# A change to a kernel

A Trainium2 kernel in raw Bass. Each change is traced through the code before it is run; then its result is given, and at the end why.

## The inputs

From the reference program:

~~~python
kernel_name = 'mk_vit_tower_cls_d1_tok_img1024_r4_7c8c5a'
~~~

The reference program's inputs, by name, type and shape:

~~~text
x: float32 [8, 64, 256, 4]
cls_tok: float32 [1, 1, 256]
L0_tok_Wq_w: float32 [64, 64]
L0_tok_Wq_b: float32 [64]
L0_tok_Wk_w: float32 [64, 64]
L0_tok_Wk_b: float32 [64]
L0_tok_Wv_w: float32 [64, 64]
L0_tok_Wv_b: float32 [64]
L0_tok_w_bias: float32 [256, 256]
L0_tok_out_w: float32 [256, 256]
L0_tok_out_b: float32 [256]
L0_tok_ln_g: float32 [256]
L0_tok_ln_b: float32 [256]
L0_tok_local_mask: bool [256, 256]
L0_attn_Wq: float32 [256, 256]
L0_attn_Wk: float32 [256, 256]
L0_attn_Wv: float32 [256, 256]
L0_attn_Wb: float32 [16, 256]
L0_attn_Wo: float32 [256, 256]
L0_attn_conv_q: float32 [256, 4]
L0_attn_conv_k: float32 [256, 4]
L0_attn_conv_v: float32 [256, 4]
L0_attn_o_norm_w: float32 [16]
L0_ffn_Wg: float32 [8, 256]
L0_ffn_W1: float32 [8, 512, 256]
L0_ffn_W2: float32 [8, 512, 256]
L0_ffn_W3: float32 [8, 256, 512]
~~~

## The kernel

This version passes the check below. Parts that the changes do not touch are left out, as marked.

~~~python
from contextlib import ExitStack
import concourse.bass as bass
from concourse import mybir
F32 = mybir.dt.float32
I32 = mybir.dt.int32
U32 = mybir.dt.uint32
BF16 = mybir.dt.bfloat16
U8 = mybir.dt.uint8
ALU = mybir.AluOpType
ACT = mybir.ActivationFunctionType
AX = mybir.AxisListType.X
ds = bass.ds
P = 128
B, F, L, H, D = 8, 64, 256, 4, 64
C = H * F
T = L + 1
NH, HD = 16, C // 16
TAPS = 4
RING = 16
PART = RING // 2
E, FF, TOPK = 8, 512, 2
CJ = C // P
FJ = FF // P
TT = L // P
NTILE = B * TT + 1
PAIRS = B * T * TOPK
NT = (PAIRS + E * (P - 1)) // P
WORK = 5360 + HD * T
ROW = C + 2
REGION = B * T + P
EPS_LN = 1e-5
EPS = 1e-6
SEED = 0x5F3759DF
PEEL = 4
MID = T // 2
REST = 175
class Steps:
    def __init__(self, eng, sem):
        self.eng, self.sem, self.base, self.n = eng, sem, 0, 0
    def mark(self, ins):
        ins.then_inc(self.sem, 1)
        self.n += 1
        return self.base + self.n
    def link(self, ins):
        self.eng.wait_ge(self.sem, self.mark(ins))
    def turn(self, base, i, per):
        self.base, self.n = base + i * per, 0
class Batch:
    def __init__(self, n, half, slot):
        self.n, self.half, self.slot = n, half, slot
def pair(i):
    return Batch(2 * i + 2, i + 1, 0), Batch(2 * i + 3, i + 1, 1), Batch(2 * i + 1, i, 1)
def around(i):
    return [Batch(2 * i + k, i + k // 2, k % 2) for k in range(2, 6)]
def six(i):
    return [Batch(4 * i + k, 2 * i + k // 2, k % 2) for k in range(3, 9)]
def fixed(n):
    return Batch(n, n // 2, n % 2)
def vit_block(nc, x_ch, x_tok, cls_tok, tWq, tWk, tWv, tbq, tbk, tbv, w_bias, mask, out_w, out_b, ln_g, ln_b,
              aWq, aWk, aWv, aWb, aWo, conv_q, conv_k, conv_v, o_norm, Wg, W1, W2, W3, out):
    with ExitStack() as ctx:
        def sb(name, shape, dt=F32):
            return ctx.enter_context(nc.sbuf_tensor(name, shape, dt))
        def sem(name):
            return ctx.enter_context(nc.semaphore(name))
        expert_in = nc.dram_tensor("expert_in", [E * REGION, ROW], F32).ap()
        pair_out = nc.dram_tensor("pair_out", [TOPK * (NTILE * P + 1), C], F32).ap()
        ident = sb("ident", [P, P])
        ones = sb("ones", [P, P])
        before = sb("before", [P, P])
# ... lines 71 to 78 left out
        outb = sb("outb", [P, C])
        lng = sb("lng", [P, C])
        lnb = sb("lnb", [P, C])
        wqkv = sb("wqkv", [P, 3, CJ, C])
        wb = sb("wb", [P, CJ, NH])
        wo = sb("wo", [P, CJ, C])
        taps = sb("taps", [P, 3, CJ, TAPS])
        onw = sb("onw", [P, 1])
        wg = sb("wg", [P, CJ, E])
        w1 = sb("w1", [P, E, CJ, FF])
        w2 = sb("w2", [P, E, CJ, FF])
        h = sb("h", [P, NTILE, C])
        big = sb("big", [P, NTILE * ROW])
        x1T = big[:, 0:CJ * B * T].rearrange("p (j b t) -> p j b t", j=CJ, b=B)
        squares = big[:, 0:HD * T].rearrange("p (d t) -> p d t", d=HD)
        nbk = squares
        x2 = big[:, :].rearrange("p (n c) -> p n c", c=ROW)
        kq = sb("kq", [P, 2, HD, T])
        w3 = kq[:, :, :, :].rearrange("p w d t -> p (w d t)")[:, 0:E * FJ * C].rearrange(
            "p (e j c) -> p e j c", e=E, j=FJ)
        betaL = sb("betaL", [P, T])
        nbeta = sb("nbeta", [P, T])
        eps_q = sb("eps_q", [P, T])
        sumsq = sb("sumsq", [P, T])
        root = sb("root", [P, T])
        roott = sb("roott", [P, T])
        work = sb("work", [P, WORK])
        def cut(at, shape):
            n = 1
            for s in shape:
                n *= s
            names = "abcd"[:len(shape)]
            v = work[:, at:at + n]
            if len(shape) == 1:
                return v
            return v.rearrange("p (%s) -> p %s" % (" ".join(names), " ".join(names)),
                               **{k: s for k, s in zip(names, shape)})
        spare = w2[:, :, :, :].rearrange("p e c f -> p (e c f)")
        def lent(at, shape):
            n = 1
            for s in shape:
                n *= s
            names = "abcd"[:len(shape)]
            return spare[:, at:at + n].rearrange("p (%s) -> p %s" % (" ".join(names), " ".join(names)),
                                                 **{k: s for k, s in zip(names, shape)})
        xtok = lent(0, [2, TT, C])
        kvb = lent(1024, [2, CJ, L])
        ekv = lent(2048, [2, 2, 2, C])
        eq = lent(4096, [CJ, L])
        yT = lent(4608, [2, CJ, L])
        den1 = lent(5632, [CJ, L])
        hs = lent(6144, [TT, C])
        x1 = lent(6656, [2, TT, C])
        x1c = lent(7680, [C])
        pre = cut(0, [6, T + TAPS - 1])
        conv = cut(1560, [6, T])
        act_ = [sumsq, eps_q] + [cut(3102 + n * T, [T]) for n in range(4)]
        bet = [root, roott]
        xT = cut(4130, [2, CJ, L])
        squares_q = cut(0, [HD, T])
        vL = cut(WORK - HD * T, [HD, T])
        qS = cut(0, [RING, HD, HD])
        prod = cut(4096, [2, HD, HD + 1])
        outer = cut(4640, [HD, HD])
        S = cut(4896, [HD, HD])
        u = cut(5152, [HD])
        pairs = wqkv[:, 0:2, :, :].rearrange("p w j (m d) -> p (w j m d)", d=HD)[:, 0:PART * HD * 8].rearrange(
            "p (t m d) -> p t m d", t=PART, m=HD)
        fours = wqkv[:, 2, :, :].rearrange("p j c -> p (j c)").rearrange("p (t m d) -> p t m d", t=PART, m=HD)
        eights = outw[:, 0, :].rearrange("p (t m d) -> p t m d", t=PART, m=HD)
        oT = cut(0, [2, CJ, T])
        oTc = cut(1100, [CJ, B])
        x2T = cut(2048, [CJ, TT, P])
        zero_rows = outw[:, :, :].rearrange("p j c -> p (j c)")[:, 0:ROW]
        xs = cut(4096, [2, ROW])
        xsT = cut(4612, [2, C])
        hid = cut(5124, [2, FF])
        sil = cut(6148, [FF])
        hidT = cut(6660, [2, FF])
        ys = cut(7684, [2, C])
        got = cut(0, [NTILE, TOPK, C])
        stats = sb("stats", [P, 2, 2, 6])
        mv = sb("mv", [P, 2, TT, 2])
        rstd = sb("rstd", [P, 2, TT])
        newv = sb("newv", [P, TT])
        newt = sb("newt", [P, TT])
        var_eps = sb("var_eps", [P, 2, TT])
        refined = sb("refined", [P, 2, TT])
        eps_ln = sb("eps_ln", [P, 1])
        cst = sb("cst", [P, 10])
        top = sb("top", [P, NTILE, 8])
        topi = sb("topi", [P, NTILE, 8], U32)
        topf = sb("topf", [P, NTILE, TOPK])
        iota_e = sb("iota_e", [P, E])
        iota_t = sb("iota_t", [P, NT])
        hot = sb("hot", [P, TOPK, NTILE, E])
        hots = sb("hots", [P, 2, TT, E], BF16)
        before16 = sb("before16", [P, P], BF16)
        ones16 = sb("ones16", [P, P], BF16)
        region = sb("region", [P, E])
        token2 = sb("token2", [P, NTILE])
        tot = sb("tot", [P, B + 2, E])
        count = sb("count", [P, E])
        ntile_f = sb("ntile_f", [P, E])
        start = sb("start", [P, E + 1])
        place = sb("place", [P, TT, E])
        pick = sb("pick", [P, TOPK, TT, E])
        slotf = sb("slotf", [P, TOPK, TT])
        slot = sb("slot", [P, TOPK, NTILE], U32)
        zslot = sb("zslot", [P, E], I32)
        gate = sb("gate", [P, TOPK, NTILE])
        gexp = sb("gexp", [P, NTILE])
        cmp = sb("cmp", [P, NT, E])
        full = sb("full", [P, E, NT])
        tile_row = sb("tile_row", [P, NT, E])
        sel = sb("sel", [P, NT, E])
        row_f = sb("row_f", [P, NT])
        row_i = sb("row_i", [P, NT], I32)
        other = sb("other", [P, 2])
        pair_id = sb("pair_id", [P, 2], U32)
        etab_f = sb("etab_f", [P, NT])
        etab = sb("etab", [P, NT], I32)
        ps = ctx.enter_context(nc.psum_tensor("ps", [P, 8, 512], F32))
        kvp = [ps[:, n, :].rearrange("p (j c) -> p j c", j=CJ) for n in range(2)]
        qp = ps[:, 2, :].rearrange("p (j l) -> p j l", j=CJ)
        ndp = [ps[:, 3 + n, :].rearrange("p (w l) -> p w l", w=2) for n in range(2)]
        outp = ps[:, 5, :].rearrange("p (t c) -> p t c", t=TT)
        trp = ps[:, 5, :].rearrange("p (j t) -> p j t", j=CJ)
        clp = ps[:, 7, 0:CJ * B].rearrange("p (j b) -> p j b", j=CJ)
        ld_first = sem("ld_first")
        ld_small = sem("ld_small")
        ld_attn = sem("ld_attn")
        ld_ffn = sem("ld_ffn")
        ld_down = sem("ld_down")
        zslot_ready = sem("zslot_ready")
        zeroed = sem("zeroed")
        near_step = sem("near_step")
        near_ready = sem("near_ready")
        place_ready = sem("place_ready")
        other_ready = sem("other_ready")
        pair_ready = sem("pair_ready")
        x_loaded = [sem(f"x_loaded{s}") for s in range(2)]
        pool_const = sem("pool_const")
        blocks0 = sem("blocks0")
        ew_ready = sem("ew_ready")
        wm_ready = sem("wm_ready")
        xb_ready = sem("xb_ready")
        kv_ready = sem("kv_ready")
        q_ready = sem("q_ready")
        kvb_ready = sem("kvb_ready")
        ek_ready = sem("ek_ready")
        ekv_ready = sem("ekv_ready")
        eq_ready = sem("eq_ready")
        nd_ready = sem("nd_ready")
        y_ready = sem("y_ready")
        h_ready = sem("h_ready")
        h_taken = sem("h_taken")
        x1_ready = sem("x1_ready")
        tr_ready = sem("tr_ready")
        x1T_ready = sem("x1T_ready")
        c_ready = sem("c_ready")
        qkv_ready = sem("qkv_ready")
        taken = sem("taken")
        pad_ready = sem("pad_ready")
        conv_ready = sem("conv_ready")
        act_ready = sem("act_ready")
        relay = [sem(f"relay{n}") for n in range(6)]
        brelay = [sem(f"brelay{s}") for s in range(2)]
        sq_ready = sem("sq_ready")
        norm_step = sem("norm_step")
        sum_ready = sem("sum_ready")
        root_near = sem("root_near")
        root_ready = sem("root_ready")
        var_ready = sem("var_ready")
        rstd_ready = sem("rstd_ready")
        beta_exp = sem("beta_exp")
        beta_ready = sem("beta_ready")
        nbeta_ready = sem("nbeta_ready")
        rest_ready = sem("rest_ready")
        scan_ready = sem("scan_ready")
        scan_step = sem("scan_step")
        bv_put = sem("bv_put")
        q_read = sem("q_read")
        summed = sem("summed")
        o_sq = sem("o_sq")
        o_done = sem("o_done")
        o_ready = sem("o_ready")
        wo_ready = sem("wo_ready")
        oT_loaded = [sem(f"oT_loaded{s}") for s in range(2)]
        oc_ready = sem("oc_ready")
        p_ready = sem("p_ready")
        x2_ready = sem("x2_ready")
        t2_ready = sem("t2_ready")
        x2T_ready = sem("x2T_ready")
        sc_ready = sem("sc_ready")
        sc_taken = sem("sc_taken")
        hot_ready = sem("hot_ready")
        rank_ready = sem("rank_ready")
        gd_ready = sem("gd_ready")
        ge_ready = sem("ge_ready")
        slot_ready = sem("slot_ready")
        etab_ready = sem("etab_ready")
        scattered = sem("scattered")
        xs_loaded = [sem(f"xs_loaded{s}") for s in range(2)]
        xst_ready = sem("xst_ready")
        xsT_ready = sem("xsT_ready")
        up_ready = sem("up_ready")
        gt_ready = sem("gt_ready")
        sil_ready = sem("sil_ready")
        hid_ready = sem("hid_ready")
        ht_ready = sem("ht_ready")
        hidT_ready = sem("hidT_ready")
        y2_ready = sem("y2_ready")
        ys_ready = sem("ys_ready")
        ys_stored = [sem(f"ys_stored{s}") for s in range(2)]
# ... lines 294 to 297 left out
        stored = sem("stored")
        dve_step = sem("dve_step")
        act_step = sem("act_step")
        pool_step = sem("pool_step")
# ... lines 302 to 325 left out
        N_FIRST, N_SMALL, N_ATTN = 16 * len(first_loads), 16 * len(plain_loads), 16 * len(attn_loads)
        ffn_loads = []
        for e in range(E):
            ffn_loads += [(w1[:, e, :, :], W1[e].rearrange("(a p) f -> p a f", p=P)),
                          (w2[:, e, :, :], W2[e].rearrange("(a p) f -> p a f", p=P))]
        N_FFN = 16 * len(ffn_loads)
        def ge(eng, s, v):
            if not (isinstance(v, int) and v <= 0):
                eng.wait_ge(s, v)
        def apart(eng, s, v):
            if not isinstance(v, int):
                v = eng.to_reg(v)
                eng.wait_ge(ld_small, N_SMALL)
            eng.wait_ge(s, v)
# ... lines 340 to 342 left out
            def load_x(b):
                sp.dma_start(xT[:, b.slot, :, :], x_ch[ds(b.n, 1), :, :].rearrange("o (a p) l -> p (o a) l", p=P)
                             ).then_inc(x_loaded[b.slot], 16)
                sp.dma_start(xtok[:, b.slot, :, :], x_tok[ds(b.n, 1), :, :].rearrange("o (a p) c -> p (o a) c", p=P)
                             ).then_inc(x_loaded[b.slot], 16)
# ... lines 348 to 356 left out
            def reload_x(b):
                ge(sp, q_ready, b.n - 1)
                ge(sp, h_taken, b.n - 1)
                load_x(b)
# ... lines 361 to 396 left out
            def load_tile(j):
                row = sp.value_load(row_i[0:1, ds(j.n, 1)], min_val=0, max_val=E * REGION - P)
                sp.dma_start(xs[:, j.slot, :], expert_in[ds(row, P), :]).then_inc(xs_loaded[j.slot], 16)
# ... lines 400 to 424 left out
        def _(pool):
# ... lines 426 to 447 left out
            def newton(y, v, t, ready):
                st.link(nc.gpsimd.tensor_tensor(t, y, y, ALU.mult))
                step = st.mark(nc.gpsimd.tensor_tensor(t, v, t, ALU.mult))
                apart(pool, pool_step, step)
                st.link(nc.gpsimd.tensor_scalar(t, t, -0.5, 1.5, ALU.mult, ALU.add))
                nc.gpsimd.tensor_tensor(y, y, t, ALU.mult).then_inc(ready, 1)
# ... lines 454 to 468 left out
            def mix(b):
                pool.wait_ge(x_loaded[b.slot], 32 * b.half + 32)
                nc.gpsimd.tensor_tensor(xtok[:, b.slot, :, :], xtok[:, b.slot, :, :],
                                        outb[:, :].unsqueeze(1).to_broadcast([P, TT, C]),
                                        ALU.add).then_inc(xb_ready, 1)
                for lt in range(2):
                    pool.wait_ge(ek_ready, 2 * b.n + (lt + 1))
                    nc.gpsimd.tensor_tensor(
                        ekv[:, b.slot, lt, 0, :].rearrange("p (j c) -> p j c", j=CJ),
                        ekv[:, b.slot, lt, 1, :].rearrange("p (j c) -> p j c", j=CJ),
                        kvb[:, lt, :, P:2 * P], ALU.mult).then_inc(ekv_ready, 1)
            def turn(b, prev):
                if b is not None:
                    mix(b)
                if prev is not None:
                    rsqrt(2 * prev.n + 1)
                    rsqrt(2 * prev.n + 2)
# ... lines 486 to 509 left out
            G = nc.gpsimd.tensor_tensor
            def read_S(t, n):
                apart(pool, scan_step, 8 * t + 8)
                q_t = kq[:, 1, :, ds(t, 1)].rearrange("p d o -> p (o d)")
                G(qS[:, n % RING, :, :], S, q_t.unsqueeze(1).to_broadcast([P, HD, HD]), ALU.mult).then_inc(q_read, 1)
# ... lines 515 to 561 left out
                        for k in range(TOPK):
                            nc.gpsimd.indirect_dma_start(
                                out=expert_in, out_offset=bass.IndirectOffsetOnAxis(ap=slot[0:rows, k, n:n + 1], axis=0),
                                in_=x2[0:rows, n, :], in_offset=None).then_inc(scattered, 16)
            def results_out(j):
                ge(pool, ys_stored[1 - j.slot], 16 * (j.half + j.slot))
                apart(pool, ys_ready, j.n + 1)
                nc.gpsimd.indirect_dma_start(
                    out=pair_out, out_offset=bass.IndirectOffsetOnAxis(ap=pair_id[:, j.slot:j.slot + 1], axis=0),
                    in_=ys[:, j.slot, :], in_offset=None).then_inc(ys_stored[j.slot], 16)
            results_out(fixed(0))
            results_out(fixed(1))
            with pool.Fori(0, (NT - 2) // 2) as i:
                for j in pair(i)[:2]:
                    results_out(j)
            for b in range(1, B, 2):
                pool.wait_ge(share_ready, b + 1)
                pool.wait_ge(half_ready, 2 * b + 2)
                nc.gpsimd.tensor_tensor(h[:, 2 * b:2 * b + 2, :], h[:, 2 * b:2 * b + 2, :],
                                        got[:, 2 * b:2 * b + 2, 1, :], ALU.add).then_inc(fin_ready[1], 1)
        @block.scalar
        def _(act):
            def near_root(n):
                act.wait_ge(norm_step, n + 1)
                nc.scalar.activation(root[:, :], sumsq[:, :], ACT.Ln).then_inc(act_step, 1)
                act.wait_ge(act_step, n + 2)
                nc.scalar.activation(root[:, :], root[:, :], ACT.Exp, scale=-0.5).then_inc(root_near, 1)
            act.wait_ge(ld_first, N_FIRST)
            nc.scalar.mul(neg_bq[:, :], neg_bq[:, :], -1.0).then_inc(act_step, 1)
            act.wait_ge(act_step, 1)
            def mix_front(b):
                for lt in range(2):
                    act.wait_ge(kvb_ready, 2 * b.n + (lt + 1))
                    ge(act, nd_ready, 2 * b.n - 2)
                    nc.scalar.activation(ekv[:, b.slot, lt, 1, :].rearrange("p (j c) -> p j c", j=CJ),
                                         kvb[:, lt, :, 0:P], ACT.Exp).then_inc(ek_ready, 1)
                act.wait_ge(q_ready, b.n + 1)
                ge(act, y_ready, b.n)
                nc.scalar.activation(eq[:, :, :], qp, ACT.Exp, bias=neg_bq[:, 0:1], scale=-1.0).then_inc(eq_ready, 1)
            def mix_back(b):
                act.wait_ge(tr_ready, b.n + 1)
                nc.scalar.copy(x1T[:, :, ds(b.n, 1), 1:T].rearrange("p j o t -> p j (o t)"), trp
                               ).then_inc(x1T_ready, 1)
            def unit_in(b, n):
                w, m = n // 2, n % 2
                act.wait_ge(qkv_ready, 7 * b.n + (n + 1))
                ge(act, conv_ready, 6 * b.n + (n - 5))
                bank = ps[:, 6 + (b.slot + n) % 2, 0:T]
                nc.scalar.copy(pre[:, n, TAPS - 1:], bank)
                ge(act, act_ready, 6 * b.n + (n - 5))
                nc.scalar.mul(conv[:, n, :], bank, taps[:, w, m, 3:4]).then_inc(taken, 1)
            def unit_out(b, n):
                act.wait_ge(conv_ready, 6 * b.n + (n + 1))
                ge(act, relay[n], 16 * b.n)
                nc.scalar.activation(act_[n][:, :], conv[:, n, :], ACT.Silu).then_inc(act_ready, 1)
            def beta_out(b):
                act.wait_ge(qkv_ready, 7 * b.n + 7)
                ge(act, brelay[b.slot], 16 * b.half)
                nc.scalar.copy(bet[b.slot][0:NH, :], ps[0:NH, 6 + b.slot, 0:T]).then_inc(taken, 1)
            def turn(b, prev, old):
                if old is not None:
                    for n in range(3):
                        unit_in(old, n)
                if b is not None:
                    mix_front(b)
                if old is not None:
                    for n in range(3, 6):
                        unit_in(old, n)
                    beta_out(old)
                    for n in range(6):
                        unit_out(old, n)
                if prev is not None:
                    mix_back(prev)
            act.wait_ge(pad_ready, 1)
            turn(fixed(0), None, None)
            act.wait_ge(wm_ready, 1)
            nc.scalar.activation(ew[:, :, :], ew[:, :, :], ACT.Exp).then_inc(ew_ready, 1)
            act.wait_ge(c_ready, 2)
            nc.scalar.copy(x1T[:, :, :, 0], clp).then_inc(x1T_ready, 1)
            turn(fixed(1), fixed(0), None)
            for n in range(2, PEEL):
                turn(fixed(n), fixed(n - 1), fixed(n - 2))
            with act.Fori(0, (B - PEEL) // 2) as i:
                older, prev, one, two = around(i)
                turn(one, prev, older)
                turn(two, one, prev)
            turn(None, fixed(B - 1), fixed(B - 2))
            turn(None, None, fixed(B - 1))
            for n in range(2):
                act.wait_ge(relay[n], 16 * B)
            nc.scalar.activation(squares[:, :, 0:MID], kq[:, 0, :, 0:MID], ACT.Square).then_inc(sq_ready, 1)
            for s in range(2):
                act.wait_ge(brelay[s], 16 * (B // 2))
            nc.scalar.activation(betaL[:, :], betaL[:, :], ACT.Exp, scale=-1.0).then_inc(beta_exp, 1)
            for n in range(2, 6):
                act.wait_ge(relay[n], 16 * B)
            nc.scalar.activation(squares_q, kq[:, 1, :, :], ACT.Square).then_inc(sq_ready, 1)
            near_root(0)
            act.wait_ge(beta_ready, 1)
            def put_v(t, n):
                ge(act, scan_step, 8 * t - 12 if n >= 2 else 0)
                nc.scalar.activation(prod[:, n % 2, :, HD:HD + 1], vL[:, :, ds(t, 1)], ACT.Copy,
                                     scale=betaL[:, ds(t, 1)]).then_inc(bv_put, 1)
            put_v(0, 0)
            put_v(1, 1)
            with act.Fori(0, (T - 2) // 2) as i:
                for n in (2, 3):
                    put_v(i * 2 + n, n)
            put_v(T - 1, 2)
            early = T - 1 - 2 * PART
            act.wait_ge(summed, early)
            nc.scalar.activation(squares[:, :, 0:early], kq[:, 1, :, 0:early], ACT.Square).then_inc(o_sq, 1)
            act.wait_ge(o_done, 2)
            act.wait_ge(summed, T - 1 - PART)
            nc.scalar.activation(squares[:, :, early:], kq[:, 1, :, early:], ACT.Square).then_inc(o_sq, 1)
            near_root(1)
            def near_rsqrt(b):
                rows, w = (P, TT) if b < B else (B, 1)
                act.wait_ge(var_ready, 2 * B + 2 + b)
                y = rstd[0:rows, b % 2, 0:w]
                nc.scalar.activation(y, mv[0:rows, b % 2, 0:w, 1], ACT.Ln, bias=eps_ln[0:rows, 0:1]
                                     ).then_inc(near_step, 1)
                act.wait_ge(near_step, b + 1)
                nc.scalar.activation(y, y, ACT.Exp, scale=-0.5).then_inc(near_ready, 1)
            near_rsqrt(0)
            for n in range(B + 1):
# ... lines 688 to 696 left out
            act.wait_ge(gd_ready, 1)
            nc.scalar.activation(gexp[:, :], gexp[:, :], ACT.Exp).then_inc(ge_ready, 1)
            def transposed_in(j):
                act.wait_ge(xst_ready, j.n + 1)
                ge(act, gt_ready, j.n - 1)
                nc.scalar.copy(xsT[:, j.slot, :], ps[:, 4, 0:C]).then_inc(xsT_ready, 1)
            def silu(j):
                act.wait_ge(up_ready, j.n + 1)
                ge(act, hid_ready, j.n)
                nc.scalar.activation(sil, ps[:, j.slot, :], ACT.Silu).then_inc(sil_ready, 1)
            def transposed_hidden(j):
                act.wait_ge(ht_ready, j.n + 1)
                ge(act, y2_ready, j.n - 1)
                nc.scalar.copy(hidT[:, j.slot, :], ps[:, 5, :]).then_inc(hidT_ready, 1)
            def result(j):
                act.wait_ge(y2_ready, j.n + 1)
                ge(act, ys_stored[j.slot], 16 * j.half)
                nc.scalar.copy(ys[:, j.slot, :], ps[:, 6, 0:C]).then_inc(ys_ready, 1)
            def turn(j, last, coming):
                silu(j)
                if last is not None:
                    transposed_hidden(last)
                if coming is not None:
                    transposed_in(coming)
                if last is not None:
                    result(last)
            transposed_in(fixed(0))
            turn(fixed(0), None, fixed(1))
            for n in range(1, 4):
                turn(fixed(n), fixed(n - 1), fixed(n + 1))
            with act.Fori(0, (NT - 8) // 4) as i:
                tiles = six(i)
                for k in range(1, 5):
                    turn(tiles[k], tiles[k - 1], tiles[k + 1])
            for n in range(NT - 4, NT):
                turn(fixed(n), fixed(n - 1), fixed(n + 1) if n < NT - 1 else None)
            transposed_hidden(fixed(NT - 1))
            result(fixed(NT - 1))
            for b in range(B + 1):
                rows, w = (P, TT) if b < B else (B, 1)
                act.wait_ge(got_loaded[b], 16)
                for n in range(2 * b, 2 * b + w):
                    last = nc.scalar.mul(got[0:rows, n, 1, :], got[0:rows, n, 1, :], gate[0:rows, 1, n:n + 1])
                last.then_inc(share_ready, 1)
        @block.vector
        def _(dve):
            st = Steps(dve, dve_step)
            V = nc.vector
            def variance(src, n, rows=P, s=0):
                for t in range(n):
                    last = st.mark(V.bn_stats(stats[0:rows, 0, t, :], src(t)))
                apart(dve, dve_step, last)
                for t in range(n):
                    last = V.bn_aggr(mv[0:rows, s, t, :], stats[0:rows, 0, t, :])
                    if t < n - 1:
                        st.mark(last)
                last.then_inc(var_ready, 1)
            def normed(number, dst, src, n, rows=P, s=0):
                if number is not None:
                    dve.wait_ge(rstd_ready, number + 1)
                for t in range(n):
                    last = V.tensor_scalar(dst(t), src(t), mv[0:rows, s, t, 0:1], rstd[0:rows, s, t:t + 1],
                                           ALU.subtract, ALU.mult)
                return last
            V.memset(pre[:, :, 0:TAPS - 1], 0.0).then_inc(pad_ready, 1)
            dve.wait_ge(ld_first, N_FIRST)
            variance(lambda t: h[0:B, NTILE - 1, :], 1, B)
            def keys_values(b):
                for lt in range(2):
                    dve.wait_ge(kv_ready, 2 * b.n + (lt + 1))
                    ge(dve, ekv_ready, 2 * b.n + (lt - 1))
                    V.tensor_tensor(kvb[:, lt, :, :], kvp[lt],
                                    kv_bias[:, :, :, :].rearrange("p w r d -> p (w r d)").unsqueeze(1)
                                    .to_broadcast([P, CJ, 2 * P]), ALU.add).then_inc(kvb_ready, 1)
            def mixed(b):
                dve.wait_ge(eq_ready, b.n + 1)
                ge(dve, h_ready, b.n - 1)
                for j in range(CJ):
                    dve.wait_ge(nd_ready, 2 * b.n + (j + 1))
                    last = st.mark(V.scalar_tensor_tensor(out=den1[:, j, :], in0=eq[:, j, :], scalar=1.0,
                                                          in1=ndp[j][:, 1, :], op0=ALU.add, op1=ALU.mult))
                dve.wait_ge(dve_step, last)
                st.link(V.reciprocal(den1[:, :, :], den1[:, :, :]))
                for j in range(CJ):
                    last = V.tensor_tensor(yT[:, b.slot, j, :], ndp[j][:, 0, :], den1[:, j, :], ALU.mult)
                    if j == 0:
                        st.mark(last)
                last.then_inc(y_ready, 1)
            def first_variance(b):
                dve.wait_ge(h_ready, b.n + 1)
                dve.wait_ge(xb_ready, b.n + 1)
                V.tensor_tensor(hs[:, :, :], outp, xtok[:, b.slot, :, :], ALU.add).then_inc(h_taken, 1)
                dve.wait_ge(h_taken, b.n + 1)
                variance(lambda t: hs[:, t, :], TT)
                dve.wait_ge(var_ready, 2 * b.n + 2)
                for t in range(TT):
                    st.mark(V.scalar_tensor_tensor(out=hs[:, t, :], in0=hs[:, t, :], scalar=mv[:, 0, t, 0:1],
                                                   in1=lng[:, :], op0=ALU.subtract, op1=ALU.mult))
            def h_tile(b, t):
                return h[:, ds(2 * b.n + t, 1), :].rearrange("p o c -> p (o c)")
            def first_norm(b):
                scaled = st.base + st.n
                dve.wait_ge(dve_step, scaled)
                dve.wait_ge(rstd_ready, 2 * b.n + 2)
                for t in range(TT):
                    step = st.mark(V.scalar_tensor_tensor(out=h_tile(b, t), in0=hs[:, t, :],
                                                          scalar=rstd[:, 0, t:t + 1], in1=lnb[:, :],
                                                          op0=ALU.mult, op1=ALU.add))
                apart(dve, dve_step, step)
                variance(lambda t: h_tile(b, t), TT)
            def second_norm(b):
                ge(dve, tr_ready, b.n - 1)
                normed(2 * b.n + 2, lambda t: x1[:, b.slot, t, :], lambda t: h_tile(b, t), TT).then_inc(x1_ready, 1)
            def convolve(b, half):
                units = range(3 * half, 3 * half + 3)
                steps = {}
                for k in (2, 1, 0):
                    for n in units:
                        if k == 2:
                            dve.wait_ge(taken, 7 * b.n + (n + 1))
                        else:
                            dve.wait_ge(dve_step, steps[n])
                        c = conv[:, n, :]
                        last = V.scalar_tensor_tensor(out=c, in0=pre[:, n, k:T + k],
                                                      scalar=taps[:, n // 2, n % 2, k:k + 1],
                                                      in1=c, op0=ALU.mult, op1=ALU.add)
                        if k:
                            steps[n] = st.mark(last)
                        else:
                            last.then_inc(conv_ready, 1)
            def turn(b, prev, old):
                if prev is not None:
                    mixed(prev)
                if b is not None:
                    keys_values(b)
                if prev is not None:
                    first_variance(prev)
                if old is not None:
                    convolve(old, 0)
                if prev is not None:
                    first_norm(prev)
                if old is not None:
                    convolve(old, 1)
                if prev is not None:
                    second_norm(prev)
            turn(fixed(0), None, None)
            normed(0, lambda t: x1c[0:B, :], lambda t: h[0:B, NTILE - 1, :], 1, B).then_inc(c_ready, 1)
            dve.wait_ge(ld_small, N_SMALL)
            st.link(V.tensor_copy(wmask[:, :, :], wmask8[:, :, :]))
            V.tensor_tensor(ew[:, :, :], ew[:, :, :], wmask[:, :, :], ALU.mult).then_inc(wm_ready, 1)
            turn(fixed(1), fixed(0), None)
            dve.wait_ge(ld_attn, N_ATTN)
            for n in range(2, PEEL):
                start_of = st.n
                turn(fixed(n), fixed(n - 1), fixed(n - 2))
            base, per = st.n, st.n - start_of
            with dve.Fori(0, (B - PEEL) // 2) as i:
                st.turn(base, i, 2 * per)
                older, prev, one, two = around(i)
                turn(one, prev, older)
                turn(two, one, prev)
            st.base, st.n = base + per * (B - PEEL), 0
            turn(None, fixed(B - 1), fixed(B - 2))
            turn(None, None, fixed(B - 1))
            for n in range(2):
                dve.wait_ge(relay[n], 16 * B)
            st.link(V.tensor_tensor(squares[:, :, MID:], kq[:, 0, :, MID:], kq[:, 0, :, MID:], ALU.mult))
            dve.wait_ge(sq_ready, 1)
            V.tensor_reduce(sumsq[:, :], squares.rearrange("p d t -> p t d"), AX, ALU.add).then_inc(sum_ready, 1)
            dve.wait_ge(sum_ready, 1)
            V.tensor_scalar(sumsq[:, :], sumsq[:, :], EPS * EPS, None, ALU.max).then_inc(norm_step, 1)
            dve.wait_ge(beta_exp, 1)
            st.link(V.tensor_scalar(betaL[:, :], betaL[:, :], 1.0, None, ALU.add))
            V.reciprocal(betaL[:, :], betaL[:, :]).then_inc(beta_ready, 1)
            dve.wait_ge(beta_ready, 1)
            st.link(V.tensor_scalar(nbeta[:, :], betaL[:, :], -1.0, None, ALU.mult))
            dve.wait_ge(sq_ready, 2)
            st.link(V.tensor_reduce(eps_q[:, :], squares_q.rearrange("p d t -> p t d"), AX, ALU.add))
            st.link(V.tensor_scalar(eps_q[:, :], eps_q[:, :], EPS * EPS, EPS * HD, ALU.max, ALU.mult))
            dve.wait_ge(root_ready, 1)
            V.tensor_tensor(nbeta[:, :], nbeta[:, :], root[:, :], ALU.mult).then_inc(nbeta_ready, 1)
            dve.wait_ge(nbeta_ready, 1)
            k_first, wide = kq[:, 0, :, 0:REST], [P, HD, REST]
            st.link(V.tensor_tensor(nbk[:, :, 0:REST], k_first, nbeta[:, 0:REST].unsqueeze(1).to_broadcast(wide),
                                    ALU.mult))
            st.link(V.tensor_tensor(k_first, k_first, root[:, 0:REST].unsqueeze(1).to_broadcast(wide), ALU.mult))
            dve.wait_ge(rest_ready, 2)
            V.memset(S, 0.0).then_inc(scan_ready, 1)
            dve.wait_ge(scan_ready, 1)
            CUT = HD // 2 - 1
            halves = [slice(0, CUT), slice(CUT, HD)]
            wide = [[P, CUT, HD], [P, HD - CUT, HD]]
            def step(t, n, first=False):
                bk_t = nbk[:, :, ds(t, 1)].rearrange("p d o -> p (o d)")
                k_t = kq[:, 0, :, ds(t, 1)].rearrange("p d o -> p (o d)")
                for i, m in enumerate(halves):
                    if not first:
                        dve.wait_ge(scan_step, 8 * t + (i - 1))
                    V.tensor_tensor(prod[:, n, m, 0:HD], S[:, m, :], bk_t.unsqueeze(1).to_broadcast(wide[i]),
# ... lines 896 to 900 left out
                for i, m in enumerate(halves):
                    dve.wait_ge(scan_step, 8 * t + (i + 3))
                    V.tensor_tensor(outer[:, m, :], u[:, m].unsqueeze(2).to_broadcast(wide[i]),
                                    k_t.unsqueeze(1).to_broadcast(wide[i]), ALU.mult).then_inc(scan_step, 1)
                if not first:
                    dve.wait_ge(q_read, t)
                for i, m in enumerate(halves):
# ... lines 908 to 925 left out
            def stage(b):
                def of(n):
                    return (P if n < B else B, TT if n < B else 1) if 0 <= n <= B else (0, 0)
                (rows, w), (rows1, w1), (rows2, w2), (rows3, w3) = of(b), of(b - 1), of(b - 2), of(b - 3)
                tiles2, tiles3 = slice(2 * b - 4, 2 * b - 4 + w2), slice(2 * b - 6, 2 * b - 6 + w3)
                if w:
                    dve.wait_ge(p_ready, b + 1)
                    acc = ps[:, b % 2, :].rearrange("p (t c) -> p t c", t=TT)
                    added = st.mark(V.tensor_tensor(h[0:rows, 2 * b:2 * b + w, :], h[0:rows, 2 * b:2 * b + w, :],
                                                    acc[0:rows, 0:w, :], ALU.add))
                if w1:
                    y, v, t2 = (a[0:rows1, (b - 1) % 2, 0:w1] for a in (rstd, var_eps, refined))
                    dve.wait_ge(near_ready, b)
                    step = st.mark(V.tensor_tensor(t2, y, y, ALU.mult))
                if w1:
                    dve.wait_ge(dve_step, step)
                    step = st.mark(V.scalar_tensor_tensor(out=t2, in0=t2, scalar=-0.5, in1=v, op0=ALU.mult,
                                                          op1=ALU.mult))
                if w:
                    dve.wait_ge(dve_step, added)
                    for t in range(w):
                        counted = st.mark(V.bn_stats(stats[0:rows, 0, t, :], h[0:rows, 2 * b + t, :]))
                if w1:
                    dve.wait_ge(dve_step, step)
                    step = st.mark(V.scalar_tensor_tensor(out=y, in0=t2, scalar=1.5, in1=y, op0=ALU.add, op1=ALU.mult))
                if w:
                    dve.wait_ge(dve_step, counted)
                    for t in range(w):
                        last = V.bn_aggr(mv[0:rows, b % 2, t, :], stats[0:rows, 0, t, :])
                        if t < w - 1:
                            st.mark(last)
                    last.then_inc(var_ready, 1)
                if w1:
                    dve.wait_ge(dve_step, step)
                    normed(None, lambda t: x2[0:rows1, 2 * b - 2 + t, 0:C], lambda t: h[0:rows1, 2 * b - 2 + t, :], w1,
                           rows1, (b - 1) % 2).then_inc(x2_ready, 1)
                if w:
# ... lines 963 to 978 left out
                if w2:
                    dve.wait_ge(dve_step, maxed)
                    for t in range(w2):
                        last = V.max_index(topi[0:rows2, 2 * b - 4 + t, :], top[0:rows2, 2 * b - 4 + t, :],
# ... lines 983 to 994 left out
                if w3:
                    dve.wait_ge(dve_step, picked)
                    summed3 = st.mark(V.tensor_reduce(slotf[0:rows3, :, 0:w3], pick[0:rows3, :, 0:w3, :], AX, ALU.add))
                if w2:
                    dve.wait_ge(dve_step, found)
                    for k in range(TOPK):
                        marked = st.mark(V.tensor_tensor(hot[0:rows2, k, tiles2, :],
# ... lines 1002 to 1004 left out
                if w3:
                    dve.wait_ge(dve_step, summed3)
                    V.tensor_copy(slot[0:rows3, :, tiles3], slotf[0:rows3, :, 0:w3]).then_inc(slot_ready, 1)
                if w2:
                    if b - 2 == B:
                        marked = st.mark(V.memset(hots[:, b % 2, 0:w2, :], 0.0))
                    st.mark(V.tensor_copy(x2[0:rows2, tiles2, C + 1], topf[0:rows2, tiles2, 0]))
                    dve.wait_ge(dve_step, marked)
                    V.tensor_tensor(hots[0:rows2, b % 2, 0:w2, :], hot[0:rows2, 0, tiles2, :],
                                    hot[0:rows2, 1, tiles2, :], ALU.add).then_inc(hot_ready, 1)
# ... lines 1015 to 1022 left out
            V.tensor_copy(zslot[:, :], last_tot).then_inc(zslot_ready, 1)
            st.link(V.tensor_tensor(count[:, :], last_tot, region[:, :], ALU.subtract))
            st.link(V.tensor_scalar(ntile_f[:, :], count[:, :], 1.0 / P, None, ALU.mult))
            st.link(V.tensor_tensor(full[:, :, :], ntile_f[:, :].unsqueeze(2).to_broadcast([P, E, NT]),
# ... lines 1027 to 1031 left out
            def by_tile(v):
                return v.unsqueeze(1).to_broadcast([P, NT, E])
            tiles = iota_t[:, :].unsqueeze(2).to_broadcast([P, NT, E])
            step = st.mark(V.tensor_tensor(cmp[:, :, :], tiles, by_tile(start[:, 0:E]), ALU.is_ge))
            st.mark(V.tensor_tensor(tile_row[:, :, :], tiles, by_tile(start[:, 0:E]), ALU.subtract))
            dve.wait_ge(dve_step, step)
            st.mark(V.tensor_reduce(etab_f[:, :], cmp[:, :, :], AX, ALU.add))
            st.mark(V.tensor_tensor(sel[:, :, 0:E - 1], cmp[:, :, 0:E - 1], cmp[:, :, 1:E], ALU.subtract))
            st.link(V.tensor_copy(sel[:, :, E - 1], cmp[:, :, E - 1]))
            st.link(V.scalar_tensor_tensor(out=tile_row[:, :, :], in0=tile_row[:, :, :], scalar=float(P),
# ... lines 1042 to 1047 left out
            V.tensor_copy(etab[:, :], etab_f[:, :]).then_inc(etab_ready, 1)
            V.tensor_tensor(gexp[:, :], top[:, :, 1], top[:, :, 0], ALU.subtract).then_inc(gd_ready, 1)
            dve.wait_ge(ge_ready, 1)
            st.link(V.tensor_scalar(gate[:, 0, :], gexp[:, :], 1.0, None, ALU.add))
            st.link(V.reciprocal(gate[:, 0, :], gate[:, 0, :]))
            st.link(V.tensor_tensor(gate[:, 1, :], gexp[:, :], gate[:, 0, :], ALU.mult))
            def pairs_of(j):
                dve.wait_ge(xs_loaded[j.slot], 16 * j.half + 16)
                V.tensor_tensor(other[:, j.slot:j.slot + 1], xs[:, j.slot, C + 1:C + 2], etab_f[:, ds(j.n, 1)],
                                ALU.not_equal).then_inc(other_ready, 1)
                dve.wait_ge(other_ready, j.n + 1)
                ge(dve, ys_stored[j.slot], 16 * j.half)
                V.tensor_tensor(pair_id[:, j.slot:j.slot + 1], other[:, j.slot:j.slot + 1],
                                xs[:, j.slot, C:C + 1], ALU.add).then_inc(pair_ready, 1)
            def gated(j):
                pairs_of(j)
                dve.wait_ge(sil_ready, j.n + 1)
                dve.wait_ge(gt_ready, j.n + 1)
                ge(dve, ht_ready, j.n - 1)
                V.tensor_tensor(hid[:, j.slot, :], sil, ps[:, 2 + j.slot, :], ALU.mult).then_inc(hid_ready, 1)
# ... lines 1068 to 1085 left out
        def _(pe):
            mm = nc.tensor.matmul
            pe.wait_ge(pool_const, 9)
            def front(b):
                pe.wait_ge(x_loaded[b.slot], 32 * b.half + 32)
                for lt in range(2):
                    ge(pe, kvb_ready, 2 * b.n + (lt - 1))
                    for j in range(CJ):
                        last = mm(kvp[lt][:, j, :], xT[:, b.slot, j, lt * P:(lt + 1) * P],
                                  bdkv[:, :, :].rearrange("p w c -> p (w c)"), start=True, stop=True)
                    last.then_inc(kv_ready, 1)
                ge(pe, eq_ready, b.n)
                for j in range(CJ):
                    last = mm(qp[:, j, :], bdq[:, :], xT[:, b.slot, j, :], start=True, stop=True)
                last.then_inc(q_ready, 1)
            def sums(b):
                pe.wait_ge(ekv_ready, 2 * b.n + 2)
                ge(pe, y_ready, b.n)
                for j in range(CJ):
                    for w in range(2):
                        for s in range(2):
                            last = mm(ndp[j][:, w, :], ekv[:, b.slot, s, w, j * P:(j + 1) * P], ew[:, s, :],
                                      start=(s == 0), stop=(s == 1))
                    last.then_inc(nd_ready, 1)
            def project(b):
                pe.wait_ge(y_ready, b.n + 1)
                ge(pe, x1T_ready, b.n + 1)
                for t in range(TT):
                    for j in range(CJ):
                        last = mm(outp[:, t, :], yT[:, b.slot, j, t * P:(t + 1) * P], outw[:, j, :],
                                  start=(j == 0), stop=(j == CJ - 1))
                last.then_inc(h_ready, 1)
            def turn_x1(b):
                pe.wait_ge(x1_ready, b.n + 1)
                for t in range(TT):
                    for j in range(CJ):
                        last = nc.tensor.transpose(trp[:, j, t * P:(t + 1) * P], x1[:, b.slot, t, j * P:(j + 1) * P],
                                                   ident[:, :])
                last.then_inc(tr_ready, 1)
            def proj(b, units):
                rhs = [x1T[:, j, ds(b.n, 1), :].rearrange("p o t -> p (o t)") for j in range(CJ)]
                for n in units:
                    w, m = n // 2, n % 2
                    rows = P if n < 6 else NH
                    wait = ge if n < 6 or isinstance(b.n, int) else apart
                    wait(pe, taken, 7 * b.n + (n - 1))
                    for j in range(CJ):
                        lhsT = wqkv[:, w, j, m * P:(m + 1) * P] if n < 6 else wb[:, j, :]
                        last = mm(ps[0:rows, 6 + (b.slot + n) % 2, 0:T], lhsT, rhs[j],
                                  start=(j == 0), stop=(j == CJ - 1))
                    last.then_inc(qkv_ready, 1)
            def turn(b, prev, old, coming):
                if old is not None:
                    pe.wait_ge(x1T_ready, old.n + 2)
                    proj(old, range(0, 3))
                if prev is not None:
                    project(prev)
                if b is not None:
                    if isinstance(b.n, int) and b.n == 0:
                        pe.wait_ge(ew_ready, 1)
                    sums(b)
                if old is not None:
                    proj(old, range(3, 7))
                if coming is not None:
                    front(coming)
                if prev is not None:
                    turn_x1(prev)
            pe.wait_ge(ld_first, N_FIRST)
# ... lines 1154 to 1201 left out
            def ranks(b):
                w = TT if b < B else 1
                pe.wait_ge(hot_ready, b + 1)
                ge(pe, place_ready, 2 * b - 2)
                bank = ps[:, 6 + b % 2, 0:(TT + 1) * E].rearrange("p (t e) -> p t e", e=E)
                for t in range(w):
                    for m in range(t):
                        mm(bank[:, t, :], ones16[:, :], hots[:, b % 2, m, :], start=(m == 0), stop=False)
                    mm(bank[:, t, :], before16[:, :], hots[:, b % 2, t, :], start=(t == 0), stop=True)
                for t in range(w):
                    last = mm(bank[:, TT, :], ones16[:, :], hots[:, b % 2, t, :], start=(t == 0), stop=(t == w - 1))
                last.then_inc(rank_ready, 1)
# ... lines 1214 to 1225 left out
            def expert(n):
                return pe.value_load(etab[0:1, ds(n, 1)], min_val=0, max_val=E - 1)
            def rows_in(j):
                pe.wait_ge(xs_loaded[j.slot], 16 * j.half + 16)
                ge(pe, xsT_ready, j.n)
                for c in range(CJ):
                    last = nc.tensor.transpose(ps[:, 4, c * P:(c + 1) * P], xs[:, j.slot, c * P:(c + 1) * P], ident[:, :])
                last.then_inc(xst_ready, 1)
            def up(j, e, w, bank, s, taken):
                ge(pe, taken, j.n - 1)
                for c in range(CJ):
                    last = mm(ps[:, bank + j.slot, :], xsT[:, j.slot, c * P:(c + 1) * P],
                              w[:, ds(e, 1), c, :].rearrange("p o f -> p (o f)"), start=(c == 0), stop=(c == CJ - 1))
                last.then_inc(s, 1)
            def turn_hidden(j):
                pe.wait_ge(hid_ready, j.n + 1)
                ge(pe, hidT_ready, j.n)
                for f in range(FJ):
                    last = nc.tensor.transpose(ps[:, 5, f * P:(f + 1) * P], hid[:, j.slot, f * P:(f + 1) * P], ident[:, :])
                last.then_inc(ht_ready, 1)
            def down(j, e):
                pe.wait_ge(hidT_ready, j.n + 1)
                ge(pe, ys_ready, j.n)
                for f in range(FJ):
                    last = mm(ps[:, 6, 0:C], hidT[:, j.slot, f * P:(f + 1) * P],
                              w3[:, ds(e, 1), f, :].rearrange("p o c -> p (o c)"), start=(f == 0), stop=(f == FJ - 1))
                last.then_inc(y2_ready, 1)
            def ffn(j, e, prev, e_prev, coming):
                pe.wait_ge(xsT_ready, j.n + 1)
                up(j, e, w1, 0, up_ready, sil_ready)
                if prev is not None:
                    if e_prev is None:
                        e_prev = expert(prev.n)
                    turn_hidden(prev)
                up(j, e, w2, 2, gt_ready, hid_ready)
                if coming is not None:
                    rows_in(coming)
                if prev is not None:
                    down(prev, e_prev)
            rows_in(fixed(0))
# ... lines 1266 to 1285 left out
def kernel(**inputs):
# ... lines 1287 to 1309 left out
    for name, a in arrays:
        a = np.ascontiguousarray(a)
        feed["in_" + name] = a
        args.append(nc.dram_tensor("in_" + name, a.shape, mybir.dt.from_np(a.dtype), kind="ExternalInput").ap())
    out = nc.dram_tensor("out", [B, T, C], F32, kind="ExternalOutput").ap()
# ... lines 1315 to 1317 left out
~~~

## The check

Each version is built for the chip and then run in the instruction-level simulator with its race detector on. The run must end, and the outputs must be finite and agree with the reference within bounds. A version can fail by a data race, a semaphore race, a deadlock, NaN or inf, wrong values, a read of memory that it has not written, or a refusal by the build. The simulator fills memory that was never written with NaN and refuses most reads of bytes that still belong to an earlier tile. The race detector takes semaphore waits and drains, with what follows from them, as order. Queue order serves between TensorE's matmuls and transposes, except in the row-tile case below; on another engine it does not order a compute instruction's write after an earlier compute instruction's read, whatever the distance. It also counts as data races, when nothing orders them, two engines on one PSUM bank and 32-partition quadrant, reads included; two matmuls from different row tiles of one tiling mode into one bank and quadrant; and two Pool instructions in which different Q7 cores both read or both write the same 16 partitions, the cores being counted from each operand's start partition. A wait on an engine's compute instruction covers its earlier compute instructions. Most reads of SBUF or PSUM bytes last written under another tensor's name are refused, padding included.

## Change 1, to the kernel above

~~~diff
--- before.py
+++ after.py
@@ -135,6 +135,7 @@
         act_ = [sumsq, eps_q] + [cut(3102 + n * T, [T]) for n in range(4)]
         bet = [root, roott]
         xT = cut(4130, [2, CJ, L])
+        rden = w1[:, E - 1, CJ - 1, :].rearrange("p (j l) -> p j l", j=CJ)
         squares_q = cut(0, [HD, T])
         vL = cut(WORK - HD * T, [HD, T])
         qS = cut(0, [RING, HD, HD])
@@ -231,6 +232,9 @@
         eq_ready = sem("eq_ready")
         nd_ready = sem("nd_ready")
         y_ready = sem("y_ready")
+        den_ready = sem("den_ready")
+        rden_step = sem("rden_step")
+        rden_near = sem("rden_near")
         h_ready = sem("h_ready")
         h_taken = sem("h_taken")
         x1_ready = sem("x1_ready")
@@ -618,7 +622,16 @@
                 act.wait_ge(qkv_ready, 7 * b.n + 7)
                 ge(act, brelay[b.slot], 16 * b.half)
                 nc.scalar.copy(bet[b.slot][0:NH, :], ps[0:NH, 6 + b.slot, 0:T]).then_inc(taken, 1)
+            def inverse(b):
+                nc.scalar.preload_act_table_set("natural_log_exp_and_others")
+                act.wait_ge(den_ready, 2 * b.n + 2)
+                ge(act, y_ready, b.n)
+                nc.scalar.activation(rden[:, :, :], den1[:, :, :], ACT.Ln).then_inc(rden_step, 1)
+                act.wait_ge(rden_step, b.n + 1)
+                nc.scalar.activation(rden[:, :, :], rden[:, :, :], ACT.Exp, scale=-1.0).then_inc(rden_near, 1)
             def turn(b, prev, old):
+                if prev is not None:
+                    inverse(prev)
                 if old is not None:
                     for n in range(3):
                         unit_in(old, n)
@@ -773,12 +786,16 @@
                 ge(dve, h_ready, b.n - 1)
                 for j in range(CJ):
                     dve.wait_ge(nd_ready, 2 * b.n + (j + 1))
-                    last = st.mark(V.scalar_tensor_tensor(out=den1[:, j, :], in0=eq[:, j, :], scalar=1.0,
-                                                          in1=ndp[j][:, 1, :], op0=ALU.add, op1=ALU.mult))
-                dve.wait_ge(dve_step, last)
-                st.link(V.reciprocal(den1[:, :, :], den1[:, :, :]))
+                    V.scalar_tensor_tensor(out=den1[:, j, :], in0=eq[:, j, :], scalar=1.0,
+                                           in1=ndp[j][:, 1, :], op0=ALU.add, op1=ALU.mult).then_inc(den_ready, 1)
+            def finish_mix(b):
+                dve.wait_ge(rden_near, b.n + 1)
+                st.link(V.tensor_tensor(den1[:, :, :], den1[:, :, :], rden[:, :, :], ALU.mult))
+                st.link(V.scalar_tensor_tensor(out=rden[:, :, :], in0=den1[:, :, :], scalar=2.0, in1=rden[:, :, :],
+                                               op0=ALU.subtract, op1=ALU.mult))
                 for j in range(CJ):
-                    last = V.tensor_tensor(yT[:, b.slot, j, :], ndp[j][:, 0, :], den1[:, j, :], ALU.mult)
+                    last = V.scalar_tensor_tensor(out=yT[:, b.slot, j, :], in0=ndp[j][:, 0, :], scalar=-1.0,
+                                                  in1=rden[:, j, :], op0=ALU.mult, op1=ALU.mult)
                     if j == 0:
                         st.mark(last)
                 last.then_inc(y_ready, 1)
@@ -830,6 +847,7 @@
                 if b is not None:
                     keys_values(b)
                 if prev is not None:
+                    finish_mix(prev)
                     first_variance(prev)
                 if old is not None:
                     convolve(old, 0)
~~~

### Trace

1. The hunks, in order.
- `rden` is a view of `w1[:, E - 1, CJ - 1, :]`, split `(j l)` with j = 2.
- Three new semaphores: `den_ready`, `rden_step`, `rden_near`.
- ACT gets `inverse(b)`: a table preload, Ln of `den1` into `rden`, then in-place Exp with scale -1. `turn` calls `inverse(prev)` first.
- DVE `mixed` keeps only the two `den1` writes, now incrementing `den_ready`. The mark, the `dve_step` wait and the reciprocal go.
- DVE `finish_mix` does a Newton step over `den1` and `rden`, then writes `yT` from `ndp` and `rden`, with `y_ready`.
- DVE `turn` calls `finish_mix(prev)` after `keys_values(b)` and before `first_variance(prev)`.

2. Shape and space. `w1` is `[P, E, CJ, FF]`, so the slice has 512 floats = 2 x 256 = CJ x L, the shape of `den1` (`lent(5632, [CJ, L])`). No SBUF is added. `w1` is declared before the `rden` line. The name under which `rden` is written and read is `w1` throughout, so no cross-name read arises.

3. Who else writes those bytes? Only the pair `(w1[:, e, :, :], W1[e]...)` for e = 7 in `ffn_loads`. Could that DMA land while `rden` is live? The issuing lines are left out, so its exact wait cannot be quoted. What is printed: one list interleaves w1 and w2 by expert, and the w2 tensor holds `xtok`, `den1`, `x1` and the rest in `spare`. `w2[:, 0]` is floats 0 to 1023, the `xtok` buffers, read by `first_variance(7)` after `y_ready` 8. A loop in list order reaches `w1[:, 7]` only after `w2[:, 0]`, whose wait must cover that read, hence also the last `rden` read, which increments `y_ready`. Only an unseen split of the list could break this; that remains a residual doubt.

4. First data in `rden`. `activation(rden[:, :, :], den1[:, :, :], ACT.Ln)` writes all 512 floats before Exp reads them. `den1` is fully written by j = 0 and j = 1; ACT waits `den_ready` at 2b+2. For b = 0 that is 2, b = 4 gives 10, b = 7 gives 16; DVE increments twice per batch, so the last count is 16. The wait on the second increment covers the first instruction. Exp waits `rden_step` b+1, the count after its own Ln. The Trainium skill's ScalarE page says ACTIVATE applies scale before the function, so Exp with scale -1 yields exp(-ln d), about 1/d.

5. Arithmetic. With r0 near 1/d: `den1 = d*r0`. Then `rden = (den1 - 2)*r0 = -(2 - d*r0)*r0 = -r1`. Finally `yT = (num * -1) * (-r1) = num*r1`. The signs close, and the Newton step squares the Ln/Exp relative error, so the result is near fp32. d is (1 + eq) times a sum of exponentials, positive wherever the old reciprocal was finite.

6. DVE read-after-write inside `finish_mix`. The wait `rden_near` b+1 is met only after ACT passed `den_ready` 2b+2, so both `den1` writes are complete by transitivity, without the removed wait. The multiply is linked, the second op is linked, and the `yT` ops read `rden` after that. Operands: `ndp[j][:, 0, :]` is the only PSUM input, `rden` is SBUF; `den1` and `rden` both start at partition 0, so there is no quadrant difference. All are fp32.

7. Reuse between batches. Can Ln for b overwrite `rden` while DVE still reads b-1? `ge(act, y_ready, b.n)`: for b = 1 it needs 1, the increment on the j = 1 `yT` op of batch 0, which covers j = 0. Can `mixed(b)` overwrite `den1` under ACT's Ln of b-1? DVE already waited `rden_near` b in `finish_mix(b-1)`, and its own last reader of `den1` was linked. Both close.

8. The PSUM banks. The `ndp` banks 3 and 4 are now held across `keys_values(b)`. PE `sums(b)` waits `ge(pe, y_ready, b.n)`, met only by the last `yT` of batch b-1, so it cannot write early. `eq` is overwritten only after `ge(act, y_ready, b.n)` in `mix_front`. `keys_values` touches banks 0 and 1, whose waits are unchanged.

9. Does the removed wait leave something else unordered? Later DVE writes include `kvb`, `hs`, `stats` and `mv`. `kvb` of b waits `ekv_ready` 2b+lt-1, after Pool and, through `ek_ready`, ACT read the old data. `hs`, `stats` and `mv` are written after the two links of `finish_mix`, whose waits cover every earlier DVE op, including `second_norm` of the previous batch. `yT` slot reuse is still guarded by `ge(dve, h_ready, b.n - 1)`, made in `mixed` before `finish_mix`.

10. Step counts. The old `mixed` used four `dve_step` increments; the new pair uses three (two links, one mark). `per` comes from `st.n - start_of` on the n = 3 turn, and the loop adds `2 * per`, so it adapts. Inside the loop i = 0 handles (b, prev) = (4, 3) and (5, 4); i = 1 handles (6, 5) and (7, 6). `scaled = st.base + st.n` is computed afresh after `first_variance`'s marks.

11. Deadlock, first turn. ACT `turn(1, 0, None)` opens with `inverse(0)`, needing `mixed(0)`. DVE needs `eq_ready` 1 from ACT `turn(0)` and `nd_ready` from PE `sums(0)`, which needs `ew_ready`. ACT issues the `ew` Exp before `turn(1, 0, None)`, after `wm_ready`, and DVE sends that before its own `turn(1, 0)`. Pool's `ekv` for batch 0 depends on ACT's earlier turn. No cycle.

12. Deadlock, middle: (b, prev, old) = (4, 3, 2). ACT `inverse(3)` waits on `mixed(3)`, which needs `eq_ready` 4 and `nd_ready` 7 and 8 from the previous turn, plus `h_ready` 2. DVE then runs `keys_values(4)`, needing `kv_ready` from PE `front(4)`, issued just before PE's own turn for (4, 3, 2), and `ekv_ready` up to 8 from Pool `mix(3)`. `finish_mix(3)` needs only `inverse(3)`, ahead of `unit_in(2)` in ACT order. ACT then waits `qkv_ready` for units 0 to 2, which PE computes before `project(3)`; PE `project(3)` waits `y_ready` 4, now available. `mix_front(4)` waits `y_ready` 4 and `kvb_ready`, both earlier in DVE's turn. No edge points back.

13. The end. `turn(None, 7, 6)` on both engines runs `inverse(7)` and `finish_mix(7)`; `turn(None, None, 7)` runs neither. Each of 8 batches gets one of each, so `rden_near` ends at 8.

14. The preload. The Trainium skill's ScalarE page says `natural_log_exp_and_others` holds both exp and ln, and that the compiler back end puts a load before each activation that needs one, so Silu later still gets its set. The call is a table hint, touching no SBUF or semaphore. Whether the builder accepts the call cannot be read from printed lines.

15. Weighing. No certain fault was found. The riskiest new access is the scratch in `w1[:, 7, 1, :]` against its weight DMA, closed as far as visible by the interleaved `ffn_loads` list together with `w2`'s use as `spare`. The riskiest cross-engine reuse is Ln over `rden`, closed by `ge(act, y_ready, b.n)`. The forecast is a pass.

Verdict before the run: it passes the check (chance of passing: 83 in 100).

### Result

The version passed the check. It also gave the right result on a Trainium2 chip.

## Why change 1 passed

A near version failed with a data race:

~~~text
RaceCondition: Single-core race (core 0)
WRITE(work) without proper synchronization with prior op WRITE(work) that updates relay4 to 16, but this WRITE only waited on relay4 >= 0. The prior op is SDMA packets on HWDGE queue of SP (qSPDynamicHW) engines 0,1,2,3,4,5,6,7 (#49 on engine 0).
Prior Instruction I-112 :  SP DMACopy wait:S[act_ready]>=5 out=[dt.float32@work_set+5360:[[9472, 8], [257, 16], [1, 257]]] in=[dt.float32@work_set+3616:[[9472, 128], [1, 1], [1, 257]]] queue=qSPDynamicHW mode=Copy oob_is_err=True cce_op=AluOpType.bypass single_packet=False ant_dge_precooked=False  update:S[relay4]+=16
[cut]
~~~

From that version to this one:

~~~diff
--- before.py
+++ after.py
@@ -136,5 +136,5 @@
         bet = [root, roott]
         xT = cut(4130, [2, CJ, L])
-        rden = cut(5160, [CJ, L])
+        rden = w1[:, E - 1, CJ - 1, :].rearrange("p (j l) -> p j l", j=CJ)
         squares_q = cut(0, [HD, T])
         vL = cut(WORK - HD * T, [HD, T])
~~~

The scratch `rden` holds values in every batch while other traffic runs, so its place is the weak point. `rden = w1[:, E - 1, CJ - 1, :]...` puts it in bytes whose only printed writer is the expert-weight load in `ffn_loads`.

The near version used `cut(5160, [CJ, L])`, floats 5160 to 5671 of `work`. `xT` ends at 5154, but `vL` starts at `WORK - HD * T` = 9472 - 4112 = 5360, so 312 floats overlapped. The message shows the relay DMA, source `work_set+3616` (`act_[4]`), writing `work_set+5360`, which is `vL`. It waits for `act_ready` 5, hence batch 0.

The second write is not named. It is likely the Ln of `inverse(2)`: ACT runs it at the head of `turn(3, 2, 1)`, before `unit_out(1, 4)` makes its first real `relay[4]` wait, for 16. This fits "only waited on relay4 >= 0". The rule, from the message and the check, is that two writes to the same bytes need waits or drains to order them, except where queue order serves between TensorE's matmuls and transposes.

In `w1` no relay lands. Reuse by the next batch is held by `ge(act, y_ready, b.n)` before Ln and `dve.wait_ge(rden_near, b.n + 1)` before the DVE steps.

The trace in hindsight. The forecast was right. Steps 3 and 7 decided it: the writers of the `w1` slice and the `y_ready` wait before Ln. Step 3 rested on left-out lines: it assumed the loads are issued in list order behind a wait covering `xtok`. The clean run settles that the weight load is ordered after the last use of `rden`, though not by which wait. Step 14 left acceptance of `preload_act_table_set` open, and the build settles it. The chip's right result was reported separately and agrees. The trace never looked at why `work` would be an unsafe home, which the near version shows.

To carry over. When a new scratch buffer is carved out of shared storage, compute its end as well as its start, and check each overlapping view for DMA writers from earlier batches that its instructions have not waited for.
